# A change to a kernel

A Trainium2 kernel in raw Bass. Each change is traced through the code before it is run; then its result is given, and at the end why.

## The inputs

From the reference program:

~~~python
kernel_name = 'mk_cond_resid_d2_seqx_r4_0b37c4'
~~~

The reference program's inputs, by name, type and shape:

~~~text
x: float32 [8, 256, 256]
cond_1024: float32 [8, 256]
L0_cond_weight: float32 [256, 256]
L1_cond_Wxz: float32 [256, 256]
L1_cond_bxz: float32 [256]
L1_cond_Whz: float32 [256, 256]
L1_cond_bhz: float32 [256]
L1_cond_Wxr: float32 [256, 256]
L1_cond_bxr: float32 [256]
L1_cond_Whr: float32 [256, 256]
L1_cond_bhr: float32 [256]
L1_cond_Wxh: float32 [256, 256]
L1_cond_bxh: float32 [256]
L1_cond_Whh: float32 [256, 256]
L1_cond_bhh: float32 [256]
L1_cond_Whq: float32 [256, 256]
L1_cond_bhq: float32 [256]
~~~

## The kernel

This version passes the check below. Lines that stand in the diff are not repeated here, as marked.

~~~python
import concourse.bass as bass
from concourse import mybir
from contextlib import ExitStack
def modulated_linear_then_gru(
    nc: bass.Bass,
    x_cm: bass.AP,
    cond_cm: bass.AP,
    w_mod_cm: bass.AP,
    w_in_cm: bass.AP,
    w_rec_cm: bass.AP,
    w_out_cm: bass.AP,
    gate_bias: bass.AP,
    z_bias: bass.AP,
    out_bias: bass.AP,
    out: bass.AP,
):
    fp32 = mybir.dt.float32
    bf16 = mybir.dt.bfloat16
    ALU = mybir.AluOpType
    ACT = mybir.ActivationFunctionType
    P = 128
    KC = x_cm.shape[1]
    C = P * KC
    B = cond_cm.shape[2]
# ... lines 25 to 32 stand in the diff
    GC = T * B // GROUPS
    PARTS = 3
    Z_GROUPS = PARTS + 1
    R, Z, G = 0, 1, 2
    EPS = 1e-8
    SCALE = float(C) ** -0.5
    ctx = ExitStack()
    with ctx:
        def sb(name, shape, dt=fp32):
            return ctx.enter_context(nc.sbuf_tensor(name, shape, dt))
        def pb(name):
            return ctx.enter_context(nc.psum_tensor(name, [P, 512], fp32))
# ... lines 45 to 61 stand in the diff
        ys = sb("ys", [P, KC, B])
        ys_sq = sb("ys_sq", [P, KC, B])
        w_mod_sq = sb("w_mod_sq", [P, KC, C])
        d_sq = sb("d_sq", [P, KC, B])
        minus_half = sb("minus_half", [P, KC, B])
        d = sb("d", [P, KC, B])
        xs = sb("xs", [P, KC, T, B])
        lin = sb("lin", [P, KC, T, B])
        PART = 3 * B
        hidden = sb("hidden", [P, KC, SLOTS, PARTS * PART])
        r_hidden = sb("r_hidden", [P, KC, PARTS, B])
# ... lines 73 to 82 stand in the diff
        def h_word(k, slot, part=0):
            return hidden[:, k, slot, PART * part + 2:PART * (part + 1):3]
        def h_parts(k, slot, lo, hi):
            return hidden_bf[:, k, slot, 2 * PART * lo + 5:2 * PART * hi:6]
        def rh_parts(k, lo, hi):
            return r_hidden_bf[:, k, 2 * B * lo + 1:2 * B * hi:2]
        chunk_bank = [[pb(f"chunk_bank{p}{k}") for k in range(KC)] for p in range(2)]
        z_bank = pb("z_bank")
        z_rec_bank = pb("z_rec_bank")
        y_bank = pb("y_bank")
        r_bank = pb("r_bank")
        r_gate = [bank[:, KC * BC:KC * BC + B] for bank in (r_bank, z_bank)]
        lin_bank = [[r_bank, y_bank], chunk_bank[1]]
        def pre(parity, gate, m, lo, hi):
            if gate == Z:
                return z_bank[:, m * BC + lo * B:m * BC + hi * B]
            at = 0 if gate == R else BC
            return chunk_bank[parity][m][:, at + lo * B:at + hi * B]
        ld_cond, ld_wmod, ld_bias, ld_bq = sem("ld_cond"), sem("ld_wmod"), sem("ld_bias"), sem("ld_bq")
        ld_zbias = sem("ld_zbias")
        ld_x = [sem(f"ld_x{i}") for i in range(GROUPS)]
        ld_win, ld_wrec, ld_wout = sem("ld_win"), sem("ld_wrec"), sem("ld_wout")
        dve_step = sem("dve_step")
        ys_ready = sem("ys_ready")
        wsq_ready = sem("wsq_ready")
        dsq_ready = sem("dsq_ready")
        d_sq_ready = sem("d_sq_ready")
# ... lines 110 to 122 stand in the diff
        lin_ready = sem("lin_ready")
        x1_ready = sem("x1_ready")
        y_ready = sem("y_ready")
        res_ready = sem("res_ready")
        stored = [sem(f"stored{q}") for q in range(2)]
        pre_r = [sem(f"pre_r{k}") for k in range(KC)]
        z_seeded = sem("z_seeded")
        rec_z = sem("rec_z")
        pre_g = [sem(f"pre_g{k}") for k in range(KC)]
        r_ready = [sem(f"r_ready{k}") for k in range(KC)]
        g_ready = [sem(f"g_ready{k}") for k in range(KC)]
        rh_ready = [sem(f"rh_ready{k}") for k in range(KC)]
        rh_rest = [sem(f"rh_rest{k}") for k in range(KC)]
        rh_rest2 = [sem(f"rh_rest2{k}") for k in range(KC)]
        pre_z = sem("pre_z")
        h_ready = [sem(f"h_ready{k}") for k in range(KC)]
        h_rest = [sem(f"h_rest{k}") for k in range(KC)]
        h_rest2 = [sem(f"h_rest2{k}") for k in range(KC)]
        block = ctx.enter_context(nc.Block())
        @block.sync
        def _(sp):
            sp.dma_start(cond[:, :, :], cond_cm).then_inc(ld_cond, 16)
            for q in range(2):
                sp.sem_inc(stored[q], 16)
            for k in range(KC):
                sp.sem_inc(g_ready[k], 1)
            sp.dma_start(x[:, :, 0:GC], x_cm[:, :, 0:GC]).then_inc(ld_x[0], 16)
            sp.dma_start(w_rec[:, :, :, :], w_rec_cm).then_inc(ld_wrec, 16)
            for i in range(1, GROUPS):
                at = slice(i * GC, (i + 1) * GC)
                sp.dma_start(x[:, :, at], x_cm[:, :, at]).then_inc(ld_x[i], 16)
                if i == 1:
# ... lines 155 to 209 stand in the diff
            nc.scalar.activation(w_part[0][:, :, :, :], w_rec[:, :, :, :], ACT.Copy).then_inc(part_ready, 1)
            act.wait_ge(rest_ready, 1)
            nc.scalar.activation(w_part[1][:, :, :, :], w_rec_rest[:, :, :, :], ACT.Copy).then_inc(part_ready, 1)
            def seed_z(parity, j):
                nc.scalar.activation(
# ... lines 215 to 235 stand in the diff
            def own(ins):
                done[0] += 1
                ins.then_inc(dve_step, 1)
                dve.wait_ge(dve_step, done[0])
            def split_h(slot, t1):
                for k in range(KC):
                    dve.wait_ge(h_ready[k], t1)
                    nc.vector.tensor_tensor(h_word(k, slot, 1), h_word(k, slot), h_parts(k, slot, 0, 1), ALU.subtract
                                            ).then_inc(h_rest[k], 1)
                for k in range(KC):
                    dve.wait_ge(h_rest[k], t1)
                    nc.vector.tensor_tensor(h_word(k, slot, 2), h_word(k, slot, 1), h_parts(k, slot, 1, 2), ALU.subtract
                                            ).then_inc(h_rest2[k], 1)
                nc.vector.tensor_copy(hidden[:, :, slot, 4:4 + PART:3], h_word(every_chunk, slot))
            dve.wait_ge(ld_cond, 16)
            own(nc.vector.tensor_scalar(ys[:, :, :], cond[:, :, :], SCALE, None, ALU.mult))
            nc.vector.tensor_tensor(ys_sq[:, :, :], ys[:, :, :], ys[:, :, :], ALU.mult).then_inc(ys_ready, 1)
            dve.wait_ge(ld_wmod, 16)
            nc.vector.tensor_tensor(w_mod_sq[:, :, :], w_mod[:, :, :], w_mod[:, :, :], ALU.mult).then_inc(wsq_ready, 1)
            def scale_x(i):
                dve.wait_ge(ld_x[i], 16)
                steps = slice(i * T // GROUPS, (i + 1) * T // GROUPS)
                for k in range(KC):
                    mul = nc.vector.tensor_tensor(
                        xs[:, k, steps, :], x[:, k, i * GC:(i + 1) * GC].rearrange("p (t b) -> p t b", b=B),
                        ys[:, k, :].unsqueeze(1).to_broadcast([P, T // GROUPS, B]), ALU.mult)
                mul.then_inc(xs_ready, 1)
            def modulate(i):
                dve.wait_ge(linp_ready, i + 1)
                steps = slice(i * T // GROUPS, (i + 1) * T // GROUPS)
                for k in range(KC):
                    mul = nc.vector.tensor_tensor(
                        lin[:, k, steps, :], lin_bank[i % 2][k][:, :].rearrange("p (t b) -> p t b", b=B),
                        d[:, k, :].unsqueeze(1).to_broadcast([P, T // GROUPS, B]), ALU.mult)
                mul.then_inc(lin_ready, 1)
            def take_z(parity, m):
                nc.vector.tensor_scalar(z_in[:, parity, m, :, :].rearrange("p s b -> p (s b)"),
                                        z_bank[:, m * BC:(m + 1) * BC], bias_z[:, m:m + 1], None, ALU.add)
            scale_x(0)
            dve.wait_ge(dsq_ready, 1)
            nc.vector.tensor_scalar(d_sq[:, :, :], z_rec_bank[:, 0:KC * B].rearrange("p (k b) -> p k b", k=KC),
                                    EPS, None, ALU.add).then_inc(d_sq_ready, 1)
            for k in range(KC):
                nc.vector.tensor_copy(h_word(k, SLOTS - 1), cond[:, k, :]).then_inc(h_ready[k], 1)
# ... lines 280 to 286 stand in the diff
                                    ALU.subtract).then_inc(rest_ready, 1)
# ... lines 288 to 301 stand in the diff
            modulate(2)
            dve.wait_ge(ld_zbias, 16)
            own(nc.vector.tensor_tensor(bias_z[:, :], z_bx_bh[:, 0, :], z_bx_bh[:, 1, :], ALU.add))
            modulate(3)
            dve.wait_ge(in0_ready, 1)
            for m in range(KC):
                take_z(0, m)
            for m in range(KC):
                at = (m * Z_GROUPS + PARTS) * B
                seed = nc.vector.tensor_scalar(z_rec_bank[:, at:at + B], z_bank[:, m * BC:m * BC + B],
# ... lines 312 to 363 stand in the diff
                for k in range(KC):
                    mm = nc.tensor.matmul(cols, w[:, k, m * P:(m + 1) * P], moving(k),
                                          start=(first and k == 0), stop=True, skip_group_check=True)
                return mm
# ... lines 368 to 420 stand in the diff
                                        start=first, stop=True, skip_group_check=True)
            pe.wait_ge(ys_ready, 1)
            pe.wait_ge(wsq_ready, 1)
# ... lines 424 to 429 stand in the diff
                if i >= 2:
                    pe.wait_ge(lin_ready, i - 1)
                for m in range(KC):
                    mm = product(lin_bank[i % 2][m][:, :], w_mod, m,
                                 lambda k: xs[:, k, i * T // GROUPS:(i + 1) * T // GROUPS, :]
                                 .rearrange("p t b -> p (t b)"), True)
                mm.then_inc(linp_ready, 1)
            pe.wait_ge(ld_win, 16)
# ... lines 438 to 450 stand in the diff
            def gate_products(gate, t, p, j, parts, ready, bank1_read, rest, rest2, done):
                def products(m, k, w_parts, part):
                    for wp in range(w_parts):
                        mm = rec(pre(p, gate, m, j, j + 1), gate, m, k, wp, parts(k, part, part + 1))
                    return mm
                pe.wait_ge(ready[0], t + 1)
                products(0, 0, 3, 0)
                pe.wait_ge(bank1_read, t + 1)
                products(1, 0, 3, 0)
                pe.wait_ge(ready[1], t + 1)
                products(0, 1, 3, 0)
                products(1, 1, 3, 0)
                for k in range(KC):
                    pe.wait_ge(rest[k], t + 1)
                    products(0, k, 2, 1)
                pe.wait_ge(rest2[0], t + 1)
                products(0, 0, 1, 2)
                products(1, 0, 2, 1)
                pe.wait_ge(rest2[1], t + 1)
                products(0, 1, 1, 2).then_inc(done[0], 1)
# ... lines 471 to 500 stand in the diff
            mm.then_inc(y_ready, 1)
def kernel(**inputs):
    import numpy as np
    import concourse.bacc as bacc
    from concourse.bass_utils import run_bass_kernel_spmd
    def channel_major(a):
        return np.ascontiguousarray(np.asarray(a).T.reshape(-1, 128, a.shape[0]).transpose(1, 0, 2))
    x = np.asarray(inputs["x"])
    nb, nt, nch = x.shape
    w = {g: (inputs[f"L1_cond_Wx{g}"], inputs[f"L1_cond_Wh{g}"]) for g in "rzh"}
    gate_bias = np.zeros((96, 2, nch), x.dtype)
    for i, g in enumerate("rh"):
        for row in (0, 32, 64):
            gate_bias[row, i] = inputs[f"L1_cond_bx{g}"]
            gate_bias[row + 1, i] = inputs[f"L1_cond_bh{g}"]
    arrays = {
        "x_cm": channel_major(x.transpose(1, 0, 2).reshape(nt * nb, nch)),
        "cond_cm": channel_major(inputs["cond_1024"]),
        "w_mod_cm": channel_major(np.asarray(inputs["L0_cond_weight"]).T),
        "w_in_cm": np.ascontiguousarray(np.stack([channel_major(w[g][0]) for g in "rzh"], 1)),
        "w_rec_cm": np.ascontiguousarray(np.stack([channel_major(w[g][1]) for g in "rzh"], 1)),
        "w_out_cm": channel_major(inputs["L1_cond_Whq"]),
        "gate_bias": gate_bias,
        "z_bias": np.ascontiguousarray(np.stack(
            [inputs[f"L1_cond_b{a}z"].reshape(-1, 128).T for a in "xh"], 1)),
        "out_bias": np.ascontiguousarray(np.asarray(inputs["L1_cond_bhq"]).reshape(-1, 128).T),
    }
    nc = bacc.Bacc("TRN2", target_bir_lowering=False, num_devices=1)
    args = [nc.dram_tensor(k, a.shape, mybir.dt.from_np(a.dtype), kind="ExternalInput").ap() for k, a in arrays.items()]
    out = nc.dram_tensor("out_cm", (128, nch // 128, (nt + 16) * nb), mybir.dt.from_np(x.dtype), kind="ExternalOutput").ap()
    modulated_linear_then_gru(nc, *args, out)
    got = run_bass_kernel_spmd(nc, [arrays], core_ids=[0]).results[0]["out_cm"]
    return np.ascontiguousarray(got[:, :, 16 * nb:].reshape(128, nch // 128, nt, nb).transpose(3, 2, 1, 0).reshape(nb, nt, nch))
~~~

## The check

Each version is built for the chip and then run in the instruction-level simulator with its race detector on. The run must end, and the outputs must be finite and agree with the reference within bounds. A version can fail by a data race, a semaphore race, a deadlock, NaN or inf, wrong values, a read of memory that it has not written, or a refusal by the build. The simulator fills memory that was never written with NaN and refuses most reads of bytes that still belong to an earlier tile.

## Change 1, to the kernel above

~~~diff
--- before.py
+++ after.py
@@ -25,8 +25,6 @@
     T = x_cm.shape[2] // B
     BLOCK = 16
     BC = BLOCK * B
-    BODY = 4 * BLOCK
-    ITERS = T // BODY
     SLOTS = 2 * BLOCK
     NB = T // BLOCK
     GROUPS = 4
@@ -45,17 +43,18 @@
         def sem(name):
             return ctx.enter_context(nc.semaphore(name))
         x = sb("x", [P, KC, T * B])
-        x1, x1_rest, x1_rest2 = (sb(name, [P, KC, (1 + NB + 1) * BC]) for name in ("x1", "x1_rest", "x1_rest2"))
+        x1 = sb("x1", [P, KC, T * B])
         cond = sb("cond", [P, KC, B])
         w_mod = sb("w_mod", [P, KC, C])
-        w_in, w_in_rest, w_in_rest2 = (sb(name, [P, 3, KC, C]) for name in ("w_in", "w_in_rest", "w_in_rest2"))
-        w_out, w_out_rest, w_out_rest2 = (sb(name, [P, KC, C]) for name in ("w_out", "w_out_rest", "w_out_rest2"))
+        w_in = sb("w_in", [P, 3, KC, C])
+        w_out = sb("w_out", [P, KC, C])
         w_rec = sb("w_rec", [P, 3, KC, C])
         w_rec_rest = sb("w_rec_rest", [P, 3, KC, C])
         w_part = [sb(f"w_part{i}", [P, 3, KC, C], bf16) for i in range(PARTS)]
         bq = sb("bq", [P, KC])
-        bias_rows = sb("bias_rows", [96, 2, C])
-        ones = sb("ones", [96, BC], bf16)
+        bias_rows = sb("bias_rows", [2, 2, C])
+        ones = sb("ones", [2, 1])
+        gate_bias_cm = sb("gate_bias_cm", [P, 2, KC])
         z_bx_bh = sb("z_bx_bh", [P, 2, KC])
         bias_z = sb("bias_z", [P, KC])
         z_in = sb("z_in", [P, 2, KC, BLOCK, B])
@@ -73,10 +72,6 @@
         z_pre = sb("z_pre", [P, KC, B])
         scan_mul = sb("scan_mul", [P, KC, PART])
         result = sb("result", [P, 2, KC, BC])
-        def high(words):
-            return words.bitcast(bf16).rearrange(
-                {2: "p (c two) -> p c two", 3: "p k (c two) -> p k c two",
-                 4: "p g k (c two) -> p g k c two"}[len(words.shape)], two=2)[..., 1]
         hidden_bf = hidden[:, :, :, :].bitcast(bf16)
         r_hidden_bf = r_hidden[:, :, :, :].rearrange("p k g b -> p k (g b)").bitcast(bf16)
         every_chunk = slice(0, KC)
@@ -110,13 +105,10 @@
         exponent_ready = sem("exponent_ready")
         d_ready = sem("d_ready")
         bias_ready = sem("bias_ready")
+        bias_summed = sem("bias_summed")
         in0_ready = sem("in0_ready")
         part_ready = sem("part_ready")
         rest_ready = sem("rest_ready")
-        bulk_rest = sem("bulk_rest")
-        bulk_parts = sem("bulk_parts")
-        x1_own = sem("x1_own")
-        x1_parts = sem("x1_parts")
         z_ready = sem("z_ready")
         xs_ready = sem("xs_ready")
         linp_ready = sem("linp_ready")
@@ -155,55 +147,29 @@
                     sp.dma_start(w_out[:, :, :], w_out_cm).then_inc(ld_wout, 16)
                 if i == 2:
                     sp.dma_start(w_in[:, :, :, :], w_in_cm).then_inc(ld_win, 16)
-            def store(n, parity):
+            for n in range(NB):
                 sp.wait_ge(res_ready, (n + 1) * KC)
-                sp.dma_start(out[:, :, bass.ds(n * BC, BC)], result[:, 1 - parity, :, :]
-                             ).then_inc(stored[1 - parity], 16)
-            for it in range(ITERS):
-                for b in range(BODY // BLOCK):
-                    store(it * (BODY // BLOCK) + b, b % 2)
-            store(NB, 0)
-            sp.wait_ge(stored[0], 16 + 16 * (NB // 2))
-            sp.wait_ge(stored[1], 16 + 16 * (NB // 2 + 1))
+                sp.dma_start(out[:, :, (n + 1) * BC:(n + 2) * BC], result[:, n % 2, :, :]).then_inc(stored[n % 2], 16)
+            for q in range(2):
+                sp.wait_ge(stored[q], 16 + 16 * (NB // 2))
         @block.gpsimd
         def _(pool):
             nc.gpsimd.memset(minus_half[:, :, :], -0.5).then_inc(exponent_ready, 1)
-            nc.gpsimd.memset(x1[:, :, 0:BC], 0.0)
-            nc.gpsimd.memset(hidden[:, :, BLOCK:SLOTS - 1, 2::3], 0.0)
-            nc.gpsimd.memset(x1[:, :, (1 + NB) * BC:], 0.0).then_inc(x1_ready, 1)
             pool.wait_ge(exponent_ready, 1)
             pool.wait_ge(d_sq_ready, 1)
             nc.gpsimd.tensor_tensor(d[:, :, :], d_sq[:, :, :], minus_half[:, :, :], ALU.pow).then_inc(d_ready, 1)
-            def split_weight(w, rest, rest2, nth):
-                nc.gpsimd.tensor_tensor(rest[...], w[...], high(w[...]), ALU.subtract).then_inc(bulk_rest, 1)
-                pool.wait_ge(bulk_rest, nth)
-                nc.gpsimd.tensor_tensor(rest2[...], rest[...], high(rest[...]), ALU.subtract).then_inc(bulk_parts, 1)
             for i in range(GROUPS):
                 pool.wait_ge(lin_ready, i + 1)
                 for k in range(KC):
                     add = nc.gpsimd.tensor_tensor(
-                        x1[:, k, BC + i * GC:BC + (i + 1) * GC],
+                        x1[:, k, i * GC:(i + 1) * GC],
                         lin[:, k, :, :].rearrange("p t b -> p (t b)")[:, i * GC:(i + 1) * GC],
                         x[:, k, i * GC:(i + 1) * GC], ALU.add)
                 add.then_inc(x1_ready, 1)
-                if i == 0:
-                    pool.wait_ge(ld_wout, 16)
-                    split_weight(w_out, w_out_rest, w_out_rest2, 1)
-                if i == 2:
-                    pool.wait_ge(ld_win, 16)
-                    split_weight(w_in, w_in_rest, w_in_rest2, 2)
-            pool.wait_ge(x1_ready, 1 + GROUPS)
-            for n in range(NB):
-                cols = bass.ds((n + 2) * BC, BC)
-                nc.gpsimd.tensor_tensor(x1_rest[:, :, cols], x1[:, :, cols], high(x1[:, :, :])[:, :, cols],
-                                        ALU.subtract).then_inc(x1_own, 1)
-                pool.wait_ge(x1_own, n + 1)
-                nc.gpsimd.tensor_tensor(x1_rest2[:, :, cols], x1_rest[:, :, cols], high(x1_rest[:, :, :])[:, :, cols],
-                                        ALU.subtract).then_inc(x1_parts, 1)
         @block.scalar
         def _(act):
             act.dma_start(w_mod[:, :, :], w_mod_cm).then_inc(ld_wmod, 16)
-            act.dma_start(bias_rows[:, :, :], gate_bias).then_inc(ld_bias, 16)
+            act.dma_start(bias_rows[:, :, :], gate_bias[0:2, :, :]).then_inc(ld_bias, 16)
             act.dma_start(z_bx_bh[:, :, :], z_bias).then_inc(ld_zbias, 16)
             act.dma_start(bq[:, :], out_bias).then_inc(ld_bq, 16)
             act.wait_ge(ld_wrec, 16)
@@ -215,21 +181,21 @@
                     z_rec_bank[:, 0:KC * Z_GROUPS * B].rearrange("p (m g b) -> p m g b", m=KC, g=Z_GROUPS)[:, :, PARTS, :],
                     z_in[:, parity, :, j, :], ACT.Copy).then_inc(z_seeded, 1)
             act.wait_ge(z_seeded, 1)
-            for it in range(ITERS):
-                for s in range(BODY):
-                    t = it * BODY + s
-                    p, j = s // BLOCK % 2, s % BLOCK
-                    for k in range(KC):
-                        act.wait_ge(pre_r[k], t + 1)
-                        nc.scalar.activation(r_gate[k], pre(p, R, k, j, j + 1),
-                                             ACT.Sigmoid).then_inc(r_ready[k], 1)
-                    act.wait_ge(pre_z, t + 1)
-                    nc.scalar.activation(scan_mul[:, :, 2::3], z_pre[:, :, :], ACT.Sigmoid, scale=-1.0)
-                    for k in range(KC):
-                        act.wait_ge(pre_g[k], t + 1)
-                        nc.scalar.activation(hidden[:, k, (s - 1) % SLOTS, 3:3 + PART:3], pre(p, G, k, j, j + 1),
-                                             ACT.Tanh).then_inc(g_ready[k], 1)
-                    seed_z((s + 1) // BLOCK % 2, (s + 1) % BLOCK)
+            act.wait_ge(bias_ready, 2)
+            for t in range(T):
+                p, j = t // BLOCK % 2, t % BLOCK
+                for k in range(KC):
+                    act.wait_ge(pre_r[k], t + 1)
+                    nc.scalar.activation(r_gate[k], pre(p, R, k, j, j + 1), ACT.Sigmoid,
+                                         bias=gate_bias_cm[:, 0, k:k + 1]).then_inc(r_ready[k], 1)
+                act.wait_ge(pre_z, t + 1)
+                nc.scalar.activation(scan_mul[:, :, 2::3], z_pre[:, :, :], ACT.Sigmoid, scale=-1.0)
+                for k in range(KC):
+                    act.wait_ge(pre_g[k], t + 1)
+                    nc.scalar.activation(hidden[:, k, (t - 1) % SLOTS, 3:3 + PART:3], pre(p, G, k, j, j + 1), ACT.Tanh,
+                                         bias=gate_bias_cm[:, 1, k:k + 1]).then_inc(g_ready[k], 1)
+                if t + 1 < T:
+                    seed_z((t + 1) // BLOCK % 2, (t + 1) % BLOCK)
         @block.vector
         def _(dve):
             done = [0]
@@ -280,7 +246,7 @@
             split_h(SLOTS - 1, 1)
             nc.vector.memset(scan_mul[:, :, 0::3], 0.0)
             nc.vector.memset(scan_mul[:, :, 1::3], -1.0)
-            nc.vector.memset(ones[:, :], 1.0)
+            nc.vector.memset(ones[:, :], 1.0).then_inc(bias_ready, 1)
             scale_x(1)
             dve.wait_ge(part_ready, 1)
             nc.vector.tensor_tensor(w_rec_rest[:, :, :, :], w_rec[:, :, :, :], w_part[0][:, :, :, :],
@@ -288,14 +254,11 @@
             dve.wait_ge(d_ready, 1)
             modulate(0)
             scale_x(2)
-            dve.wait_ge(ld_bias, 16)
-            for group in (64, 32):
-                rows = bias_rows[group:group + 32, :, :]
-                own(nc.vector.tensor_tensor(rows, rows, high(rows), ALU.subtract))
             modulate(1)
             scale_x(3)
-            rows = bias_rows[64:96, :, :]
-            nc.vector.tensor_tensor(rows, rows, high(rows), ALU.subtract).then_inc(bias_ready, 1)
+            dve.wait_ge(bias_summed, 1)
+            nc.vector.tensor_copy(gate_bias_cm[:, :, :], z_rec_bank[:, KC * B:KC * B + 2 * KC]
+                                  .rearrange("p (g k) -> p g k", g=2)).then_inc(bias_ready, 1)
             dve.wait_ge(part_ready, 2)
             nc.vector.tensor_tensor(w_part[2][:, :, :, :], w_rec_rest[:, :, :, :], w_part[1][:, :, :, :],
                                     ALU.subtract).then_inc(rest_ready, 1)
@@ -312,52 +275,47 @@
                                                bias_z[:, m:m + 1], None, ALU.add)
             seed.then_inc(z_seeded, 1)
             dve.wait_ge(ld_bq, 16)
-            def finish(n, parity, k, slot_free):
+            def finish(n, k):
                 if k == 0:
-                    dve.wait_ge(stored[1 - parity], slot_free)
+                    dve.wait_ge(y_ready, n + 1)
+                    dve.wait_ge(stored[n % 2], 16 + 16 * (n // 2))
                 nc.vector.scalar_tensor_tensor(
-                    out=result[:, 1 - parity, k, :], in0=y_bank[:, k * BC:(k + 1) * BC], scalar=bq[:, k:k + 1],
-                    in1=x1[:, k, bass.ds(n * BC, BC)], op0=ALU.add, op1=ALU.add).then_inc(res_ready, 1)
-            for it in range(ITERS):
-                for s in range(BODY):
-                    t = it * BODY + s
-                    p, j = s // BLOCK % 2, s % BLOCK
-                    n = it * (BODY // BLOCK) + s // BLOCK
-                    before = (s - 1) % SLOTS
-                    for k in range(KC):
-                        dve.wait_ge(r_ready[k], t + 1)
-                        nc.vector.tensor_tensor(r_hidden[:, k, 0, :], r_gate[k], h_word(k, before),
-                                                ALU.mult).then_inc(rh_ready[k], 1)
-                    for k in range(KC):
-                        dve.wait_ge(rh_ready[k], t + 1)
-                        nc.vector.tensor_tensor(r_hidden[:, k, 1, :], r_hidden[:, k, 0, :], rh_parts(k, 0, 1),
-                                                ALU.subtract).then_inc(rh_rest[k], 1)
-                    for k in range(KC):
-                        dve.wait_ge(rh_rest[k], t + 1)
-                        nc.vector.tensor_tensor(r_hidden[:, k, 2, :], r_hidden[:, k, 1, :], rh_parts(k, 1, 2),
-                                                ALU.subtract).then_inc(rh_rest2[k], 1)
-                    dve.wait_ge(rec_z, t + 1)
-                    nc.vector.tensor_reduce(
-                        z_pre[:, :, :], z_rec_bank[:, 0:KC * Z_GROUPS * B].rearrange(
-                            "p (m g b) -> p m b g", m=KC, g=Z_GROUPS),
-                        axis=mybir.AxisListType.X, op=ALU.add).then_inc(pre_z, 1)
-                    if j in (4, 5):
-                        if j == 4:
-                            dve.wait_ge(y_ready, n + 1)
-                        finish(n, p, j - 4, it * (16 * BODY // SLOTS) + 16 * (s // SLOTS) + 16)
-                    if j in (10, 11):
-                        if j == 10:
-                            dve.wait_ge(z_ready, n + 1)
-                        take_z(1 - p, j - 10)
-                    for k in range(KC):
-                        dve.wait_ge(g_ready[k], t + 2)
-                        nc.vector.tensor_tensor_scan(hidden[:, k, s % SLOTS, 0:PART], scan_mul[:, k, :],
-                                                     hidden[:, k, before, 2:2 + PART], 0.0, ALU.mult, ALU.add
-                                                     ).then_inc(h_ready[k], 1)
-                    split_h(s % SLOTS, t + 2)
-            dve.wait_ge(y_ready, NB + 1)
+                    out=result[:, n % 2, k, :], in0=y_bank[:, k * BC:(k + 1) * BC], scalar=bq[:, k:k + 1],
+                    in1=x1[:, k, n * BC:(n + 1) * BC], op0=ALU.add, op1=ALU.add).then_inc(res_ready, 1)
+            for t in range(T):
+                p, j, n = t // BLOCK % 2, t % BLOCK, t // BLOCK
+                before = (t - 1) % SLOTS
+                for k in range(KC):
+                    dve.wait_ge(r_ready[k], t + 1)
+                    nc.vector.tensor_tensor(r_hidden[:, k, 0, :], r_gate[k], h_word(k, before),
+                                            ALU.mult).then_inc(rh_ready[k], 1)
+                for k in range(KC):
+                    dve.wait_ge(rh_ready[k], t + 1)
+                    nc.vector.tensor_tensor(r_hidden[:, k, 1, :], r_hidden[:, k, 0, :], rh_parts(k, 0, 1),
+                                            ALU.subtract).then_inc(rh_rest[k], 1)
+                for k in range(KC):
+                    dve.wait_ge(rh_rest[k], t + 1)
+                    nc.vector.tensor_tensor(r_hidden[:, k, 2, :], r_hidden[:, k, 1, :], rh_parts(k, 1, 2),
+                                            ALU.subtract).then_inc(rh_rest2[k], 1)
+                dve.wait_ge(rec_z, t + 1)
+                nc.vector.tensor_reduce(
+                    z_pre[:, :, :], z_rec_bank[:, 0:KC * Z_GROUPS * B].rearrange(
+                        "p (m g b) -> p m b g", m=KC, g=Z_GROUPS),
+                    axis=mybir.AxisListType.X, op=ALU.add).then_inc(pre_z, 1)
+                if n > 0 and j in (4, 5):
+                    finish(n - 1, j - 4)
+                if n + 1 < NB and j in (8, 9):
+                    if j == 8:
+                        dve.wait_ge(z_ready, n + 1)
+                    take_z(1 - p, j - 8)
+                for k in range(KC):
+                    dve.wait_ge(g_ready[k], t + 2)
+                    nc.vector.tensor_tensor_scan(hidden[:, k, t % SLOTS, 0:PART], scan_mul[:, k, :],
+                                                 hidden[:, k, before, 2:2 + PART], 0.0, ALU.mult, ALU.add
+                                                 ).then_inc(h_ready[k], 1)
+                split_h(t % SLOTS, t + 2)
             for k in range(KC):
-                finish(NB, 0, k, 16 + 16 * (NB // 2))
+                finish(NB - 1, k)
         @block.tensor
         def _(pe):
             def product(cols, w, m, moving, first):
@@ -368,53 +326,23 @@
             def in_tile(n, parity, gate, m, k):
                 first = k == 0 and (gate == R or (gate == Z and m == 0))
                 return nc.tensor.matmul(pre(parity, gate, m, 0, BLOCK), w_in[:, gate, k, m * P:(m + 1) * P],
-                                        x1[:, k, bass.ds((n + 1) * BC, BC)],
+                                        x1[:, k, n * BC:(n + 1) * BC],
                                         start=first, stop=True, skip_group_check=True)
             def out_tile(parity, m, k):
                 return nc.tensor.matmul(y_bank[:, m * BC:(m + 1) * BC], w_out[:, k, m * P:(m + 1) * P],
                                         h_word(k, slice(parity * BLOCK, (parity + 1) * BLOCK)),
                                         start=(m == 0 and k == 0), stop=True, skip_group_check=True)
-            PRODUCTS = ((0, 0), (1, 0), (2, 0), (0, 1), (1, 1), (0, 2))
-            W_IN = [high(w[:, :, :, :]) for w in (w_in, w_in_rest, w_in_rest2)]
-            X1 = [high(x[:, :, :]) for x in (x1, x1_rest, x1_rest2)]
-            W_OUT = [high(w[:, :, :]) for w in (w_out, w_out_rest, w_out_rest2)]
-            def in_bias(parity, gate, m, steps):
-                return nc.tensor.matmul(pre(parity, gate, m, steps.start, steps.stop),
-                                        high(bias_rows[:, :, :])[:, gate // 2, m * P:(m + 1) * P],
-                                        ones[:, 0:(steps.stop - steps.start) * B], start=False, stop=True,
-                                        skip_group_check=True)
-            def bulk_tiles(what, gate):
-                return [(what, gate, m, k, i) for m in range(KC) for k in range(KC) for i in range(len(PRODUCTS))]
-            outs, z_tiles, others = bulk_tiles("out", None), bulk_tiles("in", Z), bulk_tiles("in", R) + bulk_tiles("in", G)
-            BULK = []
-            for j in range(BLOCK):
-                for i in range(6):
-                    BULK.append((outs or (i > 0 and z_tiles) or others).pop(0))
-            HALVES = (slice(0, BLOCK // 2), slice(BLOCK // 2, BLOCK))
-            BIAS_AT = dict(zip(range(BLOCK - 8, BLOCK), [(gate, m, half) for m in range(KC) for gate in (R, G)
-                                                         for half in HALVES]))
-            def bulk(at, n, p):
-                what, gate, m, k, i = BULK[at]
-                wp, part = PRODUCTS[i]
-                cols = slice(m * P, (m + 1) * P)
-                first = k == 0 and i == 0
-                last = k == KC - 1 and m == KC - 1 and i == 5
-                if what == "out":
-                    if at == 0:
-                        pe.wait_ge(bulk_parts, 1)
-                    mm = nc.tensor.matmul(y_bank[:, m * BC:(m + 1) * BC], W_OUT[wp][:, k, cols],
-                                          h_parts(k, slice((1 - p) * BLOCK, (2 - p) * BLOCK), part, part + 1),
-                                          start=(first and m == 0), stop=True, skip_group_check=True)
-                    if last:
-                        mm.then_inc(y_ready, 1)
-                else:
-                    if gate == R and first and m == 0:
-                        pe.wait_ge(x1_parts, n + 1)
-                    mm = nc.tensor.matmul(pre(1 - p, gate, m, 0, BLOCK), W_IN[wp][:, gate, k, cols],
-                                          X1[part][:, k, bass.ds((n + 2) * BC, BC)],
-                                          start=first and (gate == R or (gate == Z and m == 0)),
-                                          stop=True, skip_group_check=True)
-                    if gate == Z and last:
+            def bulk(n, j):
+                p = n % 2
+                m, k = j % 4 // KC, j % KC
+                if j < 4:
+                    if n > 0:
+                        mm = out_tile(1 - p, m, k)
+                        if j == 3:
+                            mm.then_inc(y_ready, 1)
+                elif n + 1 < NB:
+                    mm = in_tile(n + 1, 1 - p, (Z, R, G)[j // 4 - 1], m, k)
+                    if j == 7:
                         mm.then_inc(z_ready, 1)
             def rec(cols, gate, m, k, wp, moving, first=False):
                 return nc.tensor.matmul(cols, w_part[wp][:, gate, k, m * P:(m + 1) * P], moving,
@@ -424,6 +352,14 @@
             for m in range(KC):
                 mm = product(z_rec_bank[:, m * B:(m + 1) * B], w_mod_sq, m, lambda k: ys_sq[:, k, :], m == 0)
             mm.then_inc(dsq_ready, 1)
+            pe.wait_ge(ld_bias, 16)
+            pe.wait_ge(bias_ready, 1)
+            for gate in range(2):
+                for k in range(KC):
+                    at = KC * B + gate * KC + k
+                    mm = nc.tensor.matmul(z_rec_bank[:, at:at + 1], bias_rows[:, gate, k * P:(k + 1) * P], ones[:, :],
+                                          start=False, stop=True, skip_group_check=True)
+            mm.then_inc(bias_summed, 1)
             pe.wait_ge(ld_wmod, 16)
             for i in range(GROUPS):
                 pe.wait_ge(xs_ready, i + 1)
@@ -438,13 +374,9 @@
             pe.wait_ge(lin_ready, 3)
             pe.wait_ge(x1_ready, 2)
             for gate in (Z, R, G):
-                if gate == R:
-                    pe.wait_ge(bias_ready, 1)
                 for m in range(KC):
                     for k in range(KC):
                         mm = in_tile(0, 0, gate, m, k)
-                    if gate != Z:
-                        in_bias(0, gate, m, slice(0, BLOCK))
                 if gate == Z:
                     mm.then_inc(in0_ready, 1)
             pe.wait_ge(rest_ready, 2)
@@ -471,30 +403,23 @@
                 products(1, 1, 2, 1)
                 products(1, 0, 1, 2)
                 products(1, 1, 1, 2).then_inc(done[1], 1)
-            for it in range(ITERS):
-                for s in range(BODY):
-                    t = it * BODY + s
-                    p, j = s // BLOCK % 2, s % BLOCK
-                    n = it * (BODY // BLOCK) + s // BLOCK
-                    before = (s - 1) % SLOTS
-                    gate_products(R, t, p, j, lambda k, lo, hi: h_parts(k, before, lo, hi),
-                                  h_ready, g_ready[1], h_rest, h_rest2, pre_r)
-                    pe.wait_ge(z_seeded, t + 1)
-                    for m in range(KC):
-                        for k in range(KC):
-                            for wp in range(PARTS):
-                                mm = rec(z_rec_bank[:, m * Z_GROUPS * B:(m * Z_GROUPS + PARTS) * B], Z, m, k, wp,
-                                         h_parts(k, before, 0, PARTS), m == 0 and k == 0 and wp == 0)
-                    mm.then_inc(rec_z, 1)
-                    bulk(6 * j, n, p)
-                    if j in BIAS_AT:
-                        in_bias(1 - p, *BIAS_AT[j])
-                    gate_products(G, t, p, j, rh_parts, rh_ready, r_ready[1], rh_rest, rh_rest2, pre_g)
-                    for i in range(1, 6):
-                        bulk(6 * j + i, n, p)
+            for t in range(T):
+                p, j, n = t // BLOCK % 2, t % BLOCK, t // BLOCK
+                before = (t - 1) % SLOTS
+                gate_products(R, t, p, j, lambda k, lo, hi: h_parts(k, before, lo, hi),
+                              h_ready, g_ready[1], h_rest, h_rest2, pre_r)
+                pe.wait_ge(z_seeded, t + 1)
+                for m in range(KC):
+                    for k in range(KC):
+                        for wp in range(PARTS):
+                            mm = rec(z_rec_bank[:, m * Z_GROUPS * B:(m * Z_GROUPS + PARTS) * B], Z, m, k, wp,
+                                     h_parts(k, before, 0, PARTS), m == 0 and k == 0 and wp == 0)
+                mm.then_inc(rec_z, 1)
+                gate_products(G, t, p, j, rh_parts, rh_ready, r_ready[1], rh_rest, rh_rest2, pre_g)
+                bulk(n, j)
             for k in range(KC):
                 pe.wait_ge(h_ready[k], T + 1)
-            pe.wait_ge(res_ready, KC * NB)
+            pe.wait_ge(res_ready, KC * (NB - 1))
             for m in range(KC):
                 for k in range(KC):
                     mm = out_tile(1, m, k)
~~~

### Trace

**Step 1. Hunks in order.**
- Constants: BODY and ITERS go.
- Buffers: `x1` loses its two padding blocks and becomes `[P, KC, T * B]`. The rest copies of x1, w_in and w_out go. `bias_rows` is `[2, 2, C]`, `ones` is `[2, 1]` fp32, and `gate_bias_cm` is new.
- `high` goes.
- Semaphores: `bias_summed` is added; bulk_rest, bulk_parts, x1_own and x1_parts go.
- SP: store n writes out block n+1 from `result[:, n % 2]`.
- Pool: the memsets of x1 and hidden, all splits, the waits on `ld_wout` and `ld_win`, and `pool.wait_ge(x1_ready, 1 + GROUPS)` go.
- ACT: biases come from `gate_bias_cm`, after `bias_ready` 2.
- DVE: the ones memset increments `bias_ready`, a copy out of z_rec_bank is added, `finish` is shifted, and take_z runs at j 8 and 9.
- PE: the bias sum goes into z_rec_bank; bulk is one fp32 tile per step, and `x1_parts` and `bulk_parts` are no longer waited on.

**Step 2. Sizes.** A lin bank holds 512 columns for T/4 steps of B, so T*B = 2048. `j % 4 // KC, j % KC` with the four tiles per product implies KC = 2. NB is a multiple of 4 because the old code formed T // 64 iterations. Space only shrinks.

**Step 3. Is the bias sum correct and ordered?** `product(z_rec_bank[:, m * B:...])` starts with start=True at m=0, k=0, clearing the bank's bits. The new matmuls write columns 2B to 2B+3 with `start=False`, so they overwrite. Each contracts two rows, bx and bh, against ones, giving bx+bh per channel. DVE reads the same bank for `d_sq`; could that collide with these writes? PE waits `bias_ready` 1, from the ones memset, which stands after that read on DVE's FIFO queue. The rows are covered by `pe.wait_ge(ld_bias, 16)`. DVE copies after `bias_summed` 1, and the (g k) order matches at = KC*B + gate*KC + k. ACT waits `bias_ready` 2. The next z_rec_bank writer is DVE's seed, later in DVE order. No cycle: from PE the memset needs only dsq_ready, which PE has already given.

**Step 4. Do the accumulation flags work in the new bulk?** Z tiles at j=4..7 run (m,k) = (0,0),(0,1),(1,0),(1,1), start only on the first; m=1 finds clear bits and overwrites. R at j=8..11 starts at k=0 in each chunk bank. G at 12..15 writes columns BC onward with bits cleared by R's start. Recurrent products then add. The values are right.

**Step 5. Bank conflicts from moved reads.** z_bank: PE's last Z write is at j=7 with `z_ready`; DVE waits n+1 at j=8. ACT's next r_gate[1] write needs pre_r of the following step, which needs `h_ready` from scans after take_z. PE's next Z write is a block later, behind rh_ready. y_bank: written at j 0..3 of block n, `y_ready` becomes n; `finish(n - 1, 0)` waits for n at j=4. The next write is behind later h_ready values. These hold.

**Step 6. Final counts.** For n = NB-1 the loop finishes block NB-2, so res_ready is KC*(NB-1), the value PE waits for. Then out_tile(1) reads the odd half, right for NB even, and y_ready reaches NB. SP's last wait, 16+16*(NB//2), equals the initial 16 plus NB/2 stores. finish(n) waits 16+16*(n//2): n=0 gives 16, n=2 gives 32, after store 0. No deadlock shows. The unwritten first out block is sliced away by the host.

**Step 7. Hidden without the memset.** `if n > 0` guards out_tile, so the first read is block 1's, slots 0..15, all written by scans whose `h_ready` PE has waited for. ACT at t=16 writes columns 3::3 of slot 15 while PE reads 2::3: disjoint words. Closed.

**Step 8. Who orders w_out before its first read?** Writer: `sp.dma_start(w_out[:, :, :], w_out_cm).then_inc(ld_wout, 16)`. New reader: `w_out[:, k, m * P:(m + 1) * P]` in out_tile, first at n=1, j=0. Formerly Pool did `pool.wait_ge(ld_wout, 16)` and PE took `pe.wait_ge(bulk_parts, 1)`. Both are removed. The remaining PE waits are ys_ready, wsq_ready, ld_bias, bias_ready, xs_ready, lin_ready, ld_wmod, ld_win, x1_ready, rest_ready, res_ready and the step semaphores. None is `ld_wout`, and no other engine waits for it.

Could a later SP DMA's semaphore stand in? x group 2 and w_in are issued on the same queue afterwards and are waited on. The Trainium skill's page "DMA: Bandwidth & Descriptors" says that completion is not FIFO per issuing engine and that only the full count, not a partial one, shows that a DMA's data landed. So `ld_win` does not cover w_out. The read is unordered against the DMA write. In time the DMA probably lands long before step 16, so the values may be correct, but no ordering exists.

**Step 9. Is x1 covered?** Pool increments `x1_ready` once per group, reaching 4. The memset increment is gone, so PE's unchanged `pe.wait_ge(x1_ready, 2)` now means groups 0 and 1. Each group holds NB/4 blocks. At the start, in_tile(0) is covered. At block n = NB/2 - 1, j=4, `in_tile(n + 1, ...)` reads `x1[:, k, n * BC:(n + 1) * BC]` with block index NB/2, the first column block of group 2. Nothing waits for x1_ready 3 or 4: the old `pool.wait_ge(x1_ready, 1 + GROUPS)` with `pe.wait_ge(x1_parts, n + 1)` did that, and both are gone. `lin_ready` orders DVE before Pool, not Pool before PE. DVE's finish reads the same columns as `in1`, equally uncovered. This is a second unordered pair, Pool write against PE and DVE reads.

**Step 10. Is anything refused by the build?** The matmul with two contraction rows and one fp32 column starts at partition 0; both operands are fp32 in SBUF. The ACT bias is `[P, 1]` fp32 in SBUF. The DVE copy from PSUM is fp32. Nothing shown forbids these.

**Step 11. Weighing.** The arithmetic, parities and counts hold, and no cycle was found. Two removed synchronisations leave real accesses unordered: w_out's DMA against PE's out_tile at step 16, and x1 groups 2 and 3 against in_tile and finish. Both are missing on every schedule as an ordering, and w_out comes first in the run. NaN or wrong values would need the writes to be very late, which is unlikely. The race detector is expected to report a data race.

Verdict before the run: it fails with a data race (chance of passing: 7 in 100).

### Result

The version failed with a data race.

~~~text
RaceCondition: Single-core race (core 0)
READ(x1) without proper synchronization with prior op WRITE(x1) which is Pool instruction #12, but this READ is only synchronized with Pool instructions through #11.
Prior Instruction I-111 :  PL TensorTensor wait:S[lin_ready]>=3 out=[dt.float32@x1_set+1024:[[4096, 128], [1, 512]]] in=[dt.float32@lin_set+1024:[[4096, 128], [1, 512]], dt.float32@x_set+1024:[[4096, 128], [1, 512]]] op=AluOpType.add 
Current Instruction I-18968 :  PE Matmult out=[dt.float32@z_bank_set:[[512, 128], [1, 128]]] in=[dt.float32@x1_set+1024:[[4096, 128], [1, 128]], dt.float32@w_in_set+512:[[1536, 128], [1, 128]]] start_tensor_calc=True stop_tensor_calc=True tile_size=(128, 128) tile_position=(0, 0) 
~~~

## Trying a fix

Step 9 found this: Pool instruction #12 writes `x1` columns 1024:1536, group 2 at k=0, after `lin_ready` 3. PE I-18968 reads block 8, columns 1024:1152, for Z, covered only by `pe.wait_ge(x1_ready, 2)`. Step 8's missing `ld_wout` wait is mended too.

~~~diff
--- before.py
+++ after.py
@@ -404,4 +404,6 @@
                 products(1, 0, 1, 2)
                 products(1, 1, 1, 2).then_inc(done[1], 1)
+            pe.wait_ge(x1_ready, GROUPS)
+            pe.wait_ge(ld_wout, 16)
             for t in range(T):
                 p, j, n = t // BLOCK % 2, t % BLOCK, t // BLOCK
~~~

PE now follows all four Pool groups and the w_out DMA before its step loop; DVE's `finish` inherits the x1 ordering through `y_ready`. The counts 4 and 16 are exactly reached. Pool needs only `lin_ready` 4, whose matmuls PE has already issued, so no cycle arises. No space is added. The remaining risk is a fault in the last eight blocks or in the values, which the stopped run never tested. Chance of passing: 90 in 100.

The patched version passed the check.

The pass shows that the run now ends with outputs in bounds. Waiting for all four `x1` groups cures the race but over-orders: group 2 is first read in block 7, so Pool's last adds need not come before the first steps. "Step 8's missing `ld_wout` wait is mended too" overstates: no run reported w_out or tested that wait alone. The patched version was not run on a chip.

## Why change 1 failed

The deciding rule is that, of its own semaphore's increments, a wait covers only those it counts. Engines synchronize only through semaphores, as the Trainium skill's page "Trainium Architecture — The Big Picture" says. Before the change, `pool.wait_ge(x1_ready, 1 + GROUPS)` and then `pe.wait_ge(x1_parts, n + 1)` protected the reads. A chip would miss the same order, though Pool's add probably ends long before step 116, so stale data there is possible, not shown.

The trace in hindsight. Step 9 decided it, with block NB/2 and the missing `x1_ready` 3.

Step 11 ranked the other suspicion ahead: "w_out comes first in the run". As program order that holds, step 16 before step 116, yet the failing run passed step 16 and reported only `x1`.

Step 8 went too far with "So `ld_win` does not cover w_out". The page it names, "DMA: Bandwidth & Descriptors", lets a later DMA on fewer engines finish first. It also says in the Trainium skill that each engine's semaphore increment lands after all earlier writes of that engine. Both loads have 128 partitions outermost, which gives 16 engines each, and SP issues w_in after w_out. PE waits for the full `ld_win` before its steps, so by that account w_out has landed too. The explicit `ld_wout` wait makes this independent of issue order and shape. Step 11's "Both are missing on every schedule as an ordering" goes too far for w_out for the same reason; for `x1` it holds.

The passing run bears out steps 3 to 7 and 10 in the simulator.

To carry over. When a one-time wait for a whole tensor is removed or its semaphore loses an increment, recount which producer group each remaining wait value covers, and test it against the first consumer block of every later group.
